# A change to a kernel

A Trainium2 kernel in raw Bass. Each change is traced through the code before it is run; then its result is given, and at the end why.

## The inputs

From the reference program:

~~~python
kernel_name = 'mk_seq_postln_d1_jaxref_r8_1f3d50'
~~~

The reference program's inputs, by name, type and shape:

~~~text
L0_attn_x: float32 [1, 2048, 128]
L0_attn_Wq: float32 [128, 1024]
L0_attn_Wk: float32 [128, 1024]
L0_attn_Wv: float32 [128, 256]
L0_attn_Wa: float32 [128, 8]
L0_attn_Wb: float32 [128, 8]
L0_attn_Wg: float32 [128, 256]
L0_attn_Wo: float32 [256, 128]
L0_attn_A_log: float32 [8]
L0_attn_dt_bias: float32 [8]
L0_attn_conv_q: float32 [1024, 4]
L0_attn_conv_k: float32 [1024, 4]
L0_attn_conv_v: float32 [256, 4]
L0_attn_o_norm_w: float32 [32]
L0_ffn_k0: bool [256, 512]
L0_ffn_k1: bool [512, 512]
L0_ffn_k2: bool [512, 128]
L0_ffn_s0: float32 []
L0_ffn_s1: float32 []
L0_ffn_s2: float32 []
~~~

## The kernel

This version passes the check below. Parts that the changes do not touch are left out, as marked.

~~~python
from contextlib import ExitStack
import concourse.bass as bass
from concourse import mybir
F32 = mybir.dt.float32
F16 = mybir.dt.float16
U8 = mybir.dt.uint8
ALU = mybir.AluOpType
ACT = mybir.ActivationFunctionType
AX = mybir.AxisListType
P = 128
C = 64
B = 32
BT = 256
TPB = BT // P
CPB = BT // C
TPG = 4
CPG = 2 * TPG
RING = 16
TAPS = 4
EPS = 1e-5
NEG = -1e30
W_SCALE = 64.0
WEIGHTS_AHEAD = 4
INV = 1 + 2 * (B - 2)
PARTS = ((0, 0), (0, 1), (1, 0))
SLOTS = 7
HEADS = (0, 4, 1, 5, 2, 6, 3, 7)
NSTEP = len(HEADS) + 1
LN_EXP = "natural_log_exp_and_others"
LN2 = 0.6931471805599453
def weave(*lists):
    at = [((k + 0.5) / len(steps), which, k) for which, steps in enumerate(lists) for k in range(len(steps))]
    return [lists[which][k] for _, which, k in sorted(at)]
def order(groups):
    batches = groups * TPG // TPB
    def project(b):
        if b >= batches:
            return []
        out = []
        for pos in range(NSTEP):
            out += [("begin", b, pos), ("proj", b, pos)]
            if pos >= 2 and pos % 2 == 0:
                out.append(("norm2", b, pos // 2 - 1))
        return out + [("logs", b, 0)]
    def project_first():
        at = [(b, 2 * p + k) for p in range(NSTEP // 2) for b in range(2) for k in range(2)]
        at += [(b, NSTEP - 1) for b in range(2)]
        out = []
        for n, (b, pos) in enumerate(at):
            out += [("begin", b, pos), ("proj", b, pos)]
            if n >= 2 and n % 2 == 0:
                out.append(("norm2", at[n - 1][0], at[n - 1][1] // 2))
        return out
    def relate(s, j):
        return [("decay", s, j), ("scores", s, 2 * j), ("scores", s, 2 * j + 1)]
    def invert(s):
        return [("invert", s, i) for i in range(1, B - 1)] + [("blocks", s, 0)]
    def keys(s, j):
        return [("keys", s, 2 * j), ("keys", s, 2 * j + 1)]
    def cross(s, j):
        return [("turn", s, j), ("cross1", s, j), ("cross2", s, j)]
    def phase(s, c):
        nxt = (s, c + 1) if c + 1 < CPG else (s + 1, 0)
        out = [("solve", s, c), ("state", s, c)]
        if nxt[0] == groups:
            return out + [("outs", s, c), ("o", s, c)]
        return out + [("read", *nxt), ("outs", s, c), ("readq", *nxt), ("o", s, c), ("gpq", *nxt)]
    def finish(s, j):
        return [(name, s, j) for name in ("rms", "gated", "turn_o", "mix", "ln1", "split", "up", "mid", "down", "ln2")]
    def part(steps, k, n):
        return steps[len(steps) * k // n:len(steps) * (k + 1) // n]
    steps = project_first() + [("cum", 0, 0), ("logs", 0, 0), ("logs", 1, 0), ("vals", 0, 0), ("vals", 1, 0)]
    for j in range(TPG):
        steps += relate(0, j)
    first = project(2) + part(project(3), 0, 4)
    steps += [("units", 0, 0)] + first[:5] + weave(invert(0), first[5:20]) + [("block", 0, j) for j in range(TPG)]
    steps += first[20:] + keys(0, 0) + [("read", 0, 0), ("readq", 0, 0), ("gpq", 0, 0)] + cross(0, 0)
    for s in range(groups):
        more = s + 1 < groups
        turns = invert(s + 1) if more else []
        for c in range(CPG):
            j, odd = c // 2, c % 2
            at = CPG * s + c + 13
            fill = [part(project(at // CPB), at % CPB, CPB)]
            if c + 1 < TPG:
                fill.append(cross(s, c + 1))
            elif more and c + 1 == CPG:
                fill.append([("block", s + 1, 0), ("block", s + 1, 1), ("block", s + 1, 2)] + cross(s + 1, 0))
            if j + 1 < TPG:
                fill.append(keys(s, j + 1)[odd:odd + 1])
            elif more:
                fill.append(keys(s + 1, 0)[odd:odd + 1])
            done = finish(s, j - 1) if j else finish(s - 1, TPG - 1) if s else []
            fill.append(part(done, odd, 2))
            if c % CPB == 0:
                fill.append([("gate", 2 * s + c // CPB, 0)])
            if more and c in (1, 2):
                fill.append(relate(s + 1, c - 1))
            elif more and c == 3:
                fill.append(relate(s + 1, 2) + relate(s + 1, 3) + [("units", s + 1, 0)])
            elif more and c in (4, 5, 6):
                fill.append(turns[(c - 4) * 11:(c - 3) * 11])
            if more and c % CPB == CPB - 1:
                fill.append([("vals", 2 * s + 2 + c // CPB, 0)])
            main = phase(s, c)
            steps += main[:1] + weave(main[1:], *[f for f in fill if f])
        if more:
            steps.append(("block", s + 1, 3))
    return steps + finish(groups - 1, TPG - 1)
def post_ln_block(nc, x, Wq, Wk, Wv, Wa, Wb, Wg, Wo, A_log, dt_bias, conv_q, conv_k, conv_v, o_norm_w,
                  k0, k1, k2, s0, s1, s2, out):
    T, D = x.shape
    H = A_log.shape[0]
    VD = Wv.shape[1] // H
    HV = H * VD
    F = k1.shape[0]
    assert D == P and Wq.shape[1] == H * P and HV == 2 * P and F == 4 * P and T % (TPG * P) == 0
    NT = T // P
    NG = NT // TPG
    NP = 2 * H + 2
    HH = H // 2
    steps = order(NG)
    ring_use, proj_use, pair_use, logs_before = {}, {}, {}, {}
    n_logs = 0
    for st in steps:
        name, s, i = st
        if name == "proj":
            proj_use[s, i] = len(proj_use)
        elif name == "norm2":
            pair_use[s, i] = len(pair_use)
            logs_before[s, i] = n_logs
        elif name == "logs":
            n_logs += 1
        if name in ("gate", "vals", "decay", "scores", "cross1", "cross2", "keys", "turn_o", "mix", "split",
                    "up", "mid", "down"):
            ring_use[st] = len(ring_use)
    ring_steps = list(ring_use)
    with ExitStack() as ctx:
        def sb(name, shape, dt=F32):
            return ctx.enter_context(nc.sbuf_tensor(name, shape, dt))
        def sem(name):
            return ctx.enter_context(nc.semaphore(name))
        bank = [ctx.enter_context(nc.psum_tensor(f"bank{i}", [P, 512], F32)) for i in range(4)]
        recur_ps = ctx.enter_context(nc.psum_tensor("recur_ps", [P, 2, 512], F32))
        bank += [recur_ps[:, 0, :], recur_ps[:, 1, :]]
        bank += [ctx.enter_context(nc.psum_tensor(f"bank{i}", [P, 512], F32)) for i in (6, 7)]
        proj_bank, ring_bank, norm_bank = bank[0:2], (bank[2], bank[3], bank[6]), bank[7]
        read_ps, solve_ps = recur_ps[:, 0, 0:P], recur_ps[:, 0, P:2 * P]
# ... lines 149 to 179 left out
        cneg = sb("cneg", [P, 2, TPB * H])
# ... lines 181 to 191 left out
        gate = sb("gate", [P, 2, TPB, HV])
        keyd = sb("keyd", [P, 2, H, P])
        state = sb("state", [P, 2, HV])
        state_g = sb("state_g", [P, HV])
        gpk = sb("gpk", [P, P])
        gpq = sb("gpq", [P, P])
# ... lines 198 to 233 left out
        scratch = nc.dram_tensor("scratch", (2, 2, P, B * B), F32, kind="Internal").ap()
# ... lines 235 to 274 left out
        NCONST = 12
        N_SMALL, N_W, N_MLP = 12, 3, 3
        def side(hh):
            return slice(C * hh, C * hh + C)
        def tile_heads(ap, tile):
            return ap[:, tile * H:(tile + 1) * H]
        def chunk_heads(ap, c):
            return ap[:, c * HH:(c + 1) * HH]
        def batch_of(b, h):
            c = CPB * b % RING
            return kq[:, c:c + CPB, h % HH, 2 * (h // HH):2 * (h // HH) + 2, :]
        def over(ap, n):
            return ap.unsqueeze(len(ap.shape)).to_broadcast(list(ap.shape) + [n])
        def norm_of(b):
            return norm_bank[:, b % 2 * 2 * TPB * H:(b % 2 + 1) * 2 * TPB * H]
        def heads(ap):
            return ap.rearrange("p (h v) -> p h v", v=VD)
        def wait_ring(eng, step):
            eng.wait_ge(ring_done, ring_use[step] + 1)
            return ring_bank[ring_use[step] % 3]
        def bank_read(step):
            name, s, i = step
            tile = TPG * s + i
            return {"gate": (gate_act, s + 1), "vals": (nv_done, s + 1), "decay": (darg_done, tile + 1),
                    "scores": (scores_done, 2 * TPG * s + i + 1), "keys": (keyd_done, 2 * TPG * s + i + 1),
                    "cross1": (z21_done, tile + 1), "cross2": (u12_done, tile + 1),
                    "turn_o": (ot_done, tile + 1), "mix": (ln_step, 3 * tile + 1), "split": (xlo_done, tile + 1),
                    "up": (h_lo, 2 * tile + 1), "mid": (h_lo, 2 * tile + 2), "down": (y_step, 3 * tile + 1)}[name]
        block = ctx.enter_context(nc.Block())
        @block.sync
        def _(sp):
# ... lines 306 to 323 left out
            for pos, h in enumerate(HEADS):
                for w, conv in enumerate((conv_k, conv_q)):
                    sp.dma_start(taps_qk[:, w, h * n:(h + 1) * n],
                                 conv.rearrange("c j -> (c j)")[h * n:(h + 1) * n].partition_broadcast(P)
                                 ).then_inc(ld_taps[2 * pos + w], 16)
            sp.dma_start(taps_v, conv_v.rearrange("c j -> (c j)").partition_broadcast(P)).then_inc(ld_taps[2 * H], 16)
            sp.dma_start(k0_raw, k0.rearrange("(a p) f -> p a f", p=P)).then_inc(ld_mlp, 16)
            sp.dma_start(k1_raw, k1.rearrange("(a p) f -> p a f", p=P)).then_inc(ld_mlp, 16)
            sp.dma_start(k2_raw, k2.rearrange("(a p) f -> p a f", p=P)).then_inc(ld_mlp, 16)
            def to_units(s, j):
                sp.wait_ge(scores_done, 2 * (TPG * s + j) + 2)
                for b in range(4):
                    u = (4 * j + b) * H
                    sp.dma_start(scratch[0, s % 2, u:u + H, :].rearrange("h (i t) -> i h t", t=B),
                                 nmat[b * B:(b + 1) * B, j, :, b % 2 * B:(b % 2 + 1) * B]).then_inc(unit_out, 16)
            for name, s, i in steps:
                if name == "scores" and i % 2:
                    to_units(s, i // 2)
                elif name == "units":
                    sp.wait_ge(unit_out, 16 * 4 * TPG * (s + 1))
                    if s == 0:
                        sp.wait_ge(mlpw_done, 2)
                    else:
                        for j in range(TPG):
                            sp.wait_ge(block_out[j], 16 * s)
                    sp.dma_start(unit[:, :, :].rearrange("p i t -> p (i t)"), scratch[0, s % 2]).then_inc(unit_in, 16)
                elif name == "blocks":
                    sp.wait_ge(inv_step, INV * (s + 1))
                    for j in range(TPG):
                        us = slice(4 * H * j, 4 * H * (j + 1))
                        sp.dma_start(scratch[1, s % 2, us], unit[us, :, :].rearrange("p i t -> p (i t)")
                                     ).then_inc(block_out[j], 16)
                elif name == "block":
                    if s >= 1:
                        sp.wait_ge(solve_done, CPG * (s - 1) + 2 * i + 2)
                    sp.wait_ge(zero_done, 1)
                    sp.wait_ge(block_out[i], 16 * (s + 1))
# ... lines 361 to 380 left out
        def _(pool):
            n_done = [0]
            def then_next(ins):
                n_done[0] += 1
                ins.then_inc(pool_done, 1)
                pool.wait_ge(pool_done, n_done[0])
            nc.gpsimd.memset(ones[:, :], 1.0)
            nc.gpsimd.memset(eps[:, :], EPS)
# ... lines 389 to 409 left out
            def clear():
                pool.wait_ge(wtap_done, NP)
                nc.gpsimd.memset(umat[:, :, :, :], 0.0).then_inc(zero_done, 1)
            def mlp_weights(part):
                if part == 0:
                    pool.wait_ge(ld_mlp, 16 * N_MLP)
                    pool.wait_ge(sgn_done, 1)
                    nc.gpsimd.tensor_scalar(w0_raw, k0_raw, 2.0, None, ALU.mult).then_inc(mlpw_step, 1)
                elif part == 1:
                    pool.wait_ge(mlpw_step, 1)
                    nc.gpsimd.tensor_tensor(w0[:, :], w0_raw[:, 0, :], w0_raw[:, 1, :], ALU.subtract
                                            ).then_inc(mlpw_step, 1)
                elif part == 2:
                    pool.wait_ge(mlpw_step, 2)
                    nc.gpsimd.tensor_scalar(w0[:, :], w0[:, :], s_work[:, 1:2], None, ALU.mult)
                    nc.gpsimd.tensor_scalar(w2[:, :, :], k2_raw, 2.0, -1.0, ALU.mult, ALU.add)
# ... lines 426 to 429 left out
                elif part < 7:
                    ks = slice(2 * (part - 5), 2 * (part - 4))
                    pool.wait_ge(mlpw_step, part - 2)
                    nc.gpsimd.tensor_scalar(w1[:, ks, :], w1[:, ks, :], s_work[:, 3:4], None, ALU.mult
                                            ).then_inc(mlpw_done, 1)
            def squares(b, pos):
                if pos == NSTEP - 1:
                    return
                pool.wait_ge(silu_done, proj_use[b, pos] + 1)
                if pair_use[b, pos // 2] > 0:
                    pool.wait_ge(n2_done, pair_use[b, pos // 2])
                src = batch_of(b, HEADS[pos]).rearrange("p n w t -> p n (w t)")
                nc.gpsimd.tensor_tensor(sq[:, pos % 2, :].rearrange("p (n t) -> p n t", t=2 * C), src, src, ALU.mult
                                        ).then_inc(sq_done, 1)
            def gates(b):
                pool.wait_ge(gate_act, b + 1)
                both = gate[:, b % 2, :, :].rearrange("p a (h v) -> p (a h) v", v=VD)
                nc.gpsimd.tensor_tensor(both, both, onw[:, :].unsqueeze(1).to_broadcast([P, 2 * H, VD]), ALU.mult
                                        ).then_inc(gate_done, 1)
            def decay(s, j):
                tile = TPG * s + j
                if tile >= 1:
                    pool.wait_ge(darg_done, tile)
                pool.wait_ge(g_done, 1)
                nc.gpsimd.tensor_tensor(g_tri[:, :, :], over(tile_heads(g, tile), C),
                                        tri[:, :].unsqueeze(1).to_broadcast([P, H, C]), ALU.mult
                                        ).then_inc(gtri_done, 1)
                b = tile // TPB
                pool.wait_ge(cneg_done, b + 1)
                if tile >= 2:
                    pool.wait_ge(scores_done, 2 * (tile - 1))
                    pool.wait_ge(dend_done, tile - 1)
                nc.gpsimd.tensor_tensor(dec[:, tile % 2], over(tile_heads(cneg[:, b % 2, :], tile % TPB), C),
                                        later[:, :].unsqueeze(1).to_broadcast([P, H, C]), ALU.add
                                        ).then_inc(dmask_done, 1)
            def stateg(c):
                if c > 0:
                    pool.wait_ge(state_done, c)
                nc.gpsimd.tensor_tensor(state_g[:, :].rearrange("p (w h v) -> p w h v", w=2, v=VD),
                                        state[:, c % 2, :].rearrange("p (w h v) -> p w h v", w=2, v=VD),
                                        over(decay_end[:, :, c * HH:(c + 1) * HH], VD), ALU.mult
                                        ).then_inc(stateg_done, 1)
            for name, s, i in steps:
                if name == "proj":
                    squares(s, i)
                    if s == 0 and i >= 1:
                        mlp_weights(i - 1)
                elif name == "cum":
                    clear()
                elif name == "gate":
                    gates(s)
                elif name == "decay":
                    decay(s, i)
                elif name == "read":
                    stateg(CPG * s + i)
        @block.scalar
        def _(act):
            nc.scalar.preload_act_table_set(LN_EXP)
# ... lines 488 to 497 left out
            def upper(i):
                act.wait_ge(wfull_done, i + 1)
                if i < NP:
                    nc.scalar.activation(w_taps[:, i, 0, :, :].rearrange("p j c -> p (j c)"), w_full[:, i % 2, :],
                                         ACT.Copy).then_inc(whi_done, 1)
                else:
                    nc.scalar.activation(wg16[:, 0, :], wg_raw, ACT.Copy).then_inc(whi_done, 1)
            for i in range(WEIGHTS_AHEAD):
                upper(i)
            def cum():
                act.wait_ge(cum_ps, 1)
                nc.scalar.preload_act_table_set(LN_EXP)
                nc.scalar.activation(decay_kq[:, :], bank[5][:, 0:P], ACT.Exp)
                nc.scalar.activation(decay_end[:, :, :], bank[6][:, 0:2 * P].rearrange("p (a n) -> p a n", a=2),
                                     ACT.Exp).then_inc(dg_done, 1)
            def proj(b, pos):
                if b == 0:
                    for i in range(WEIGHTS_AHEAD + 2 * pos, min(WEIGHTS_AHEAD + 2 * pos + 2, NP + 1)):
# ... lines 516 to 519 left out
                if pos == NSTEP - 1:
                    if b >= 2:
                        act.wait_ge(ring_done, ring_use[("vals", b - 2, 0)] + 1)
                    nc.scalar.activation(vT[:, b % 2, :, :, :], ps, ACT.Silu, scale=1 / W_SCALE).then_inc(silu_done, 1)
                    return
                if CPB * b >= RING:
                    act.wait_ge(readq_done, CPB * (b + 1) - RING)
                elif b == 2:
                    act.wait_ge(wtap_done, NP)
                nc.scalar.activation(batch_of(b, HEADS[pos]), ps, ACT.Silu, scale=1 / W_SCALE).then_inc(silu_done, 1)
            def gates(b):
                ps = wait_ring(act, ("gate", b, 0))
                if b >= 2:
                    act.wait_ge(o_ready, TPB * (b - 1))
                nc.scalar.activation(gate[:, b % 2, :, :], ps[:, :].rearrange("p (a n) -> p a n", a=2), ACT.Silu,
                                     scale=1 / W_SCALE).then_inc(gate_act, 1)
            def logs(b):
                nc.scalar.preload_act_table_set(LN_EXP)
                act.wait_ge(n2_max, b + 1)
                nc.scalar.activation(lnn[:, :, :], lnn[:, :, :], ACT.Ln).then_inc(log_done, 1)
                act.wait_ge(log_done, b + 1)
                if b >= 2:
                    act.wait_ge(nv_done, b - 1)
                if b >= 4:
                    act.wait_ge(rms_step, 3 * TPB * (b - 3))
                nc.scalar.activation(norm_k[:, b % 2, :], lnn[:, 0, :], ACT.Exp, scale=0.5)
                nc.scalar.activation(inv_q[:, b % 4, :], lnn[:, 1, :], ACT.Exp, scale=-0.5).then_inc(norms_done, 1)
            def decay(s, j):
                tile = TPG * s + j
                act.wait_ge(darg_done, tile + 1)
                nc.scalar.activation(dec[:, tile % 2], dec[:, tile % 2], ACT.Exp).then_inc(dec_done, 1)
                act.wait_ge(dec_done, tile + 1)
                if s >= 2:
                    act.wait_ge(keyd_done, 2 * TPG * (s - 1))
                nc.scalar.activation(dend[:, s % 2, j, :], dec[:, tile % 2, :, C - 1], ACT.Copy).then_inc(dend_done, 1)
# ... lines 555 to 558 left out
                    act.wait_ge(ring_done, ring_use[("cross2", (tile - 1) // TPG, (tile - 1) % TPG)] + 1)
# ... lines 560 to 563 left out
            def cross2(s, j):
                ps = wait_ring(act, ("cross2", s, j))
                for a in range(2):
                    rows = slice(C * a, C * a + B)
                    last = nc.scalar.activation(umat[rows, j, :, B:C],
                                                ps[rows, 0:HV].rearrange("p (h t) -> p h t", t=B), ACT.Copy)
                last.then_inc(u12_done, 1)
            def solve(s, i):
                c = CPG * s + i
                act.wait_ge(solve_done, c + 1)
                if c >= 1:
                    act.wait_ge(outs_done, c)
                nc.scalar.activation(sol[:, :], solve_ps, ACT.Copy).then_inc(sol_done, 1)
            def gated(s, j):
                tile = TPG * s + j
                nc.scalar.preload_act_table_set(LN_EXP)
# ... lines 580 to 582 left out
                act.wait_ge(rms_ln, tile + 1)
                nc.scalar.activation(orms[:, :], orms[:, :], ACT.Exp, scale=-0.5).then_inc(rms_done, 1)
            def turn_o(s, j):
                tile = TPG * s + j
                ps = wait_ring(act, ("turn_o", s, j))
                if tile >= 1:
                    act.wait_ge(ring_done, ring_use[("mix", (tile - 1) // TPG, (tile - 1) % TPG)] + 1)
                nc.scalar.activation(oT[:, :, :].rearrange("p w (a t) -> p w a t", a=2),
                                     ps[:, 0:HV].rearrange("p (a w t) -> p w a t", a=2, w=2), ACT.Copy
                                     ).then_inc(ot_done, 1)
            def ln1(s, j):
                tile = TPG * s + j
                nc.scalar.preload_act_table_set(LN_EXP)
                act.wait_ge(ln_step, 3 * tile + 3)
                nc.scalar.activation(rstd[:, :], mv[:, 1:2], ACT.Ln, bias=eps[:, 0:1]).then_inc(ln_ln, 1)
                act.wait_ge(ln_ln, tile + 1)
                nc.scalar.activation(rstd[:, :], rstd[:, :], ACT.Exp, scale=-0.5).then_inc(rstd_done, 1)
            def split(s, j):
                tile = TPG * s + j
                ps = wait_ring(act, ("split", s, j))
                if tile >= 1:
                    act.wait_ge(ring_done, ring_use[("up", (tile - 1) // TPG, (tile - 1) % TPG)] + 1)
                nc.scalar.activation(xh[:, 0, :], ps[:, 0:P], ACT.Copy).then_inc(xh_done, 1)
            def up(s, j):
                tile = TPG * s + j
                ps = wait_ring(act, ("up", s, j))
                if tile >= 1:
                    act.wait_ge(ring_done, ring_use[("mid", (tile - 1) // TPG, (tile - 1) % TPG)] + 1)
                nc.scalar.activation(h1[:, 0, :], ps[:, :], ACT.Relu).then_inc(h_hi, 1)
            def mid(s, j):
                tile = TPG * s + j
                ps = wait_ring(act, ("mid", s, j))
                if tile >= 1:
                    act.wait_ge(ring_done, ring_use[("down", (tile - 1) // TPG, (tile - 1) % TPG)] + 1)
                nc.scalar.activation(h2[:, 0, :], ps[:, :], ACT.Relu).then_inc(h_hi, 1)
            def ln2(s, j):
                tile = TPG * s + j
                nc.scalar.preload_act_table_set(LN_EXP)
                act.wait_ge(y_step, 3 * tile + 3)
                nc.scalar.activation(rstd[:, :], mv[:, 1:2], ACT.Ln, bias=eps[:, 0:1]).then_inc(y_ln, 1)
                act.wait_ge(y_ln, tile + 1)
                nc.scalar.activation(rstd[:, :], rstd[:, :], ACT.Exp, scale=-0.5).then_inc(y_rstd, 1)
            do = {"proj": proj, "decay": decay, "cross1": cross1, "cross2": cross2,
                  "solve": solve, "gated": gated, "turn_o": turn_o, "ln1": ln1, "split": split, "up": up, "mid": mid,
                  "ln2": ln2}
            for name, s, i in steps:
                if name == "logs":
                    logs(s)
                elif name == "cum":
                    cum()
                elif name == "gate":
                    gates(s)
                elif name in do:
                    do[name](s, i)
        @block.vector
        def _(dve):
            n_done = [0]
            def then_next(ins):
                n_done[0] += 1
                ins.then_inc(dve_done, 1)
                dve.wait_ge(dve_done, n_done[0])
# ... lines 644 to 705 left out
            then_next(vec.scalar_tensor_tensor(out=lnb_v, in0=pre_ab[:, :, HH:H], scalar=0.0,
                                               in1=lnp_ab[:, :, HH:H], op0=ALU.min, op1=ALU.subtract
                                               ))
            vec.tensor_scalar(lnb[:, :], lnb[:, :], LN2, None, ALU.add).then_inc(g_done, 1)
            def cum():
                dve.wait_ge(g_done, 1)
                dve.wait_ge(dg_done, 1)
                vec.tensor_tensor(lnb[:, :], lnb[:, :], bank[5][:, 0:P], ALU.subtract).then_inc(lnb_done, 1)
            def logs(b):
                dve.wait_ge(n2_done, pair_use[b, HH - 1] + 1)
                if b >= 1:
                    dve.wait_ge(norms_done, b)
                    dve.wait_ge(cneg_done, b)
                vec.tensor_scalar(lnn[:, :, :].rearrange("p w n -> p (w n)"), norm_of(b), 1e-12, None, ALU.max
                                  ).then_inc(n2_max, 1)
                dve.wait_ge(log_done, b + 1)
                if b >= 2:
                    dve.wait_ge(dmask_done, TPB * (b - 1))
                dve.wait_ge(lnb_done, 1)
                vec.tensor_tensor(cneg[:, b % 2, :], lnb[:, TPB * H * b:TPB * H * (b + 1)], lnn[:, 0, :], ALU.subtract
                                  ).then_inc(cneg_done, 1)
            def vals(b):
                ps = wait_ring(dve, ("vals", b, 0))
                dve.wait_ge(norms_done, b + 1)
                if b >= 2:
                    dve.wait_ge(rhs_done, CPB * (b - 1))
                at = TPB * b % TPG
                vec.tensor_tensor(nv[:, at:at + TPB, :].rearrange("p a (h v) -> p (a h) v", v=VD),
                                             ps[:, :].rearrange("p (h v) -> p h v", v=VD),
                                             over(norm_k[:, b % 2, :], VD), ALU.mult
                                             ).then_inc(nv_done, 1)
            def decay(s, j):
                tile = TPG * s + j
                ps = wait_ring(dve, ("decay", s, j))
                dve.wait_ge(dmask_done, tile + 1)
                vec.tensor_tensor(dec[:, tile % 2], ps[:, :].rearrange("p (h t) -> p h t", t=C),
                                             dec[:, tile % 2], ALU.add).then_inc(darg_done, 1)
            def scores(s, i):
                j, hh = i // 2, i % 2
                tile = TPG * s + j
                hs = slice(HH * hh, HH * hh + HH)
                ps = wait_ring(dve, ("scores", s, i))[:, :].rearrange("p (h w t) -> p h w t", w=2, t=C)
                dve.wait_ge(dec_done, tile + 1)
                if s >= 1:
                    dve.wait_ge(unit_out, 16 * 4 * TPG * s)
                    dve.wait_ge(ring_done, ring_use[("cross1", s - 1, j)] + 1)
                if tile >= SLOTS:
                    dve.wait_ge(outs_done, 2 * (tile - SLOTS) + 2)
                vec.scalar_tensor_tensor(out=nmat[:, j, hs, :], in0=ps[:, :, 0, :], scalar=-1.0,
                                         in1=dec[:, tile % 2, hs, :], op0=ALU.mult, op1=ALU.mult)
                vec.tensor_tensor(amat[:, tile % SLOTS, hs, :], ps[:, :, 1, :], dec[:, tile % 2, hs, :],
                                             ALU.mult).then_inc(scores_done, 1)
            def invert(s, i):
                base = INV * s
                if i == 1:
                    dve.wait_ge(unit_in, 16 * (s + 1))
                    vec.memset(unit[:, :, :].rearrange("p i t -> p (i t)")[:, 0:B * B:B + 1], 1.0).then_inc(inv_step, 1)
                n = B - 1 - i
                cut = prod[:, 0:i * n].rearrange("p (r t) -> p r t", t=n)
                dve.wait_ge(inv_step, base + 2 * i - 1)
                vec.tensor_tensor(cut, over(unit[:, 0:i, i], n), unit[:, i, i + 1:B].unsqueeze(1).to_broadcast([P, i, n]),
                                  ALU.mult).then_inc(inv_step, 1)
                dve.wait_ge(inv_step, base + 2 * i)
                vec.tensor_tensor(unit[:, 0:i, i + 1:B], unit[:, 0:i, i + 1:B], cut, ALU.add).then_inc(inv_step, 1)
            def turn(s, j):
                tile = TPG * s + j
                dve.wait_ge(block_in[j], 16 * 4 * (s + 1))
# ... lines 773 to 777 left out
                last.then_inc(t11_done, 1)
            def keys(s, i):
                j, hh = i // 2, i % 2
                tile = TPG * s + j
                ps = wait_ring(dve, ("keys", s, i))
                dve.wait_ge(dend_done, tile + 1)
                if tile >= 2:
                    dve.wait_ge(state_mm, 2 * (tile - 1))
                vec.tensor_tensor(keyd[:, tile % 2, HH * hh:HH * hh + HH, :],
                                             ps[:, :].rearrange("p (h k) -> p h k", k=P),
                                             over(dend[:, s % 2, j, HH * hh:HH * hh + HH], P), ALU.mult
                                             ).then_inc(keyd_done, 1)
# ... lines 790 to 800 left out
            def gate_read(s, i):
                c = CPG * s + i
                dve.wait_ge(readq_done, c + 1)
                if c >= 1:
                    dve.wait_ge(o_done, c)
                vec.tensor_tensor(heads(gpq[:, :]), heads(readq_ps), over(chunk_heads(decay_kq, c), VD), ALU.mult
                                  ).then_inc(gpq_done, 1)
            def new_state(s, i):
                c = CPG * s + i
                dve.wait_ge(state_mm, c + 1)
                dve.wait_ge(stateg_done, c + 1)
                vec.tensor_tensor(state[:, (c + 1) % 2, :].rearrange("p (w n) -> p w n", w=2), state_ps,
                                  state_g[:, :].rearrange("p (w n) -> p w n", w=2), ALU.add).then_inc(state_done, 1)
# ... lines 814 to 825 left out
            def rms(s, j):
# ... lines 827 to 838 left out
                vec.tensor_reduce(oss[:, :], heads(osq[:, :]), AX.X, ALU.add).then_inc(rms_step, 1)
            def gated(s, j):
                tile = TPG * s + j
                o = o_t[:, tile % TPG, :]
# ... lines 843 to 847 left out
            def layer_stats(src, step_sem, base):
                vec.bn_stats(stats[:, :], src).then_inc(step_sem, 1)
                dve.wait_ge(step_sem, base + 2)
                vec.bn_aggr(mv[:, :], stats[:, :]).then_inc(step_sem, 1)
            def mix(s, j):
                tile = TPG * s + j
                ps = wait_ring(dve, ("mix", s, j))
                dve.wait_ge(xres_in[tile % 2], 16 * (tile // 2 + 1))
                vec.tensor_tensor(x1[:, :], ps[:, 0:P], xres[:, tile % 2, :], ALU.add
                                             ).then_inc(ln_step, 1)
                dve.wait_ge(ln_step, 3 * tile + 1)
                layer_stats(x1[:, :], ln_step, 3 * tile)
            def ln1(s, j):
                tile = TPG * s + j
                dve.wait_ge(ln_step, 3 * tile + 3)
                dve.wait_ge(rstd_done, tile + 1)
                vec.tensor_scalar(xn[:, j % 2, :], x1[:, :], mv[:, 0:1], rstd[:, 0:1], ALU.subtract, ALU.mult
                                  ).then_inc(xn_done, 1)
            def split(s, j):
                tile = TPG * s + j
                ps = wait_ring(dve, ("split", s, j))
                dve.wait_ge(xh_done, tile + 1)
                vec.tensor_tensor(xh[:, 1, :], ps[:, 0:P], xh[:, 0, :], ALU.subtract
                                             ).then_inc(xlo_done, 1)
            def hidden(name, s, j, buf):
                ps = wait_ring(dve, (name, s, j))
                dve.wait_ge(h_hi, 2 * (TPG * s + j) + (2 if name == "mid" else 1))
                vec.scalar_tensor_tensor(out=buf[:, 1, :], in0=ps[:, :], scalar=0.0, in1=buf[:, 0, :],
                                                    op0=ALU.max, op1=ALU.subtract).then_inc(h_lo, 1)
            def down(s, j):
                tile = TPG * s + j
                ps = wait_ring(dve, ("down", s, j))
                vec.scalar_tensor_tensor(out=x3[:, :], in0=ps[:, 0:P], scalar=s_work[:, 5:6],
                                                    in1=xn[:, tile % 2, :], op0=ALU.mult, op1=ALU.add
                                                    ).then_inc(y_step, 1)
                dve.wait_ge(y_step, 3 * tile + 1)
                layer_stats(x3[:, :], y_step, 3 * tile)
            def ln2(s, j):
                tile = TPG * s + j
                dve.wait_ge(y_step, 3 * tile + 3)
                dve.wait_ge(y_rstd, tile + 1)
                if tile >= 2:
                    dve.wait_ge(stored[tile % 2], 16 * (tile // 2))
                vec.tensor_scalar(fin[:, tile % 2, :], x3[:, :], mv[:, 0:1], rstd[:, 0:1], ALU.subtract, ALU.mult
                                  ).then_inc(fin_done, 1)
            do = {"decay": decay, "scores": scores, "invert": invert, "turn": turn, "keys": keys,
                  "read": read, "gpq": gate_read, "state": new_state, "o": outputs, "rms": rms, "gated": gated, "mix": mix,
                  "ln1": ln1, "split": split, "down": down, "ln2": ln2}
            for name, s, i in steps:
                if name == "logs":
                    logs(s)
                elif name == "vals":
                    vals(s)
                elif name == "cum":
                    cum()
                elif name in ("up", "mid"):
                    hidden(name, s, i, h1 if name == "up" else h2)
                elif name in do:
                    do[name](s, i)
        @block.tensor
        def _(pe):
            mm = nc.tensor.matmul
            pe.wait_ge(consts, 1)
            for q in range(4):
                pe.wait_ge(ld_x[q], 16)
                for n in range(4):
                    last = nc.tensor.transpose(bank[q][:, n * P:(n + 1) * P], x_in[:, 4 * q + n, :], ident[:, :])
# ... lines 915 to 922 left out
            last.then_inc(z_ps, 1)
            def cum():
                pe.wait_ge(consts, 2)
                pe.wait_ge(g_done, 1)
                mm(bank[5][:, 0:P], upto, g[:, :], start=True, stop=True)
                for hh in range(2):
                    last = mm(bank[6][:, P * hh:P * (1 + hh)], in_chunk[:, hh, :], g[:, :], start=True, stop=True)
                last.then_inc(cum_ps, 1)
            def chunk_k(s, h, i):
                return kq[:, (CPG * s + i) % RING, h % HH, 1 + h // HH, :]
            def chunk_q(s, h, i):
                return kq[:, (CPG * s + i) % RING, h % HH, 3 * (h // HH), :]
            def take_ring(step):
                n = ring_use[step]
                if n >= 3:
                    pe.wait_ge(*bank_read(ring_steps[n - 3]))
                elif n == 2:
                    pe.wait_ge(dg_done, 1)
                return ring_bank[n % 3]
            def taps_of(b, pos, slot):
                for j in range(TAPS):
                    for n, (w_part, x_part) in enumerate(PARTS):
                        last = mm(proj_bank[proj_use[b, pos] % 2][:, slot * BT:(slot + 1) * BT],
                                  w_taps[:, 2 * pos + slot, w_part, j, :], x16[:, x_part, b * BT + j:(b + 1) * BT + j],
                                  start=(j == 0 and n == 0), stop=(j == TAPS - 1 and n == len(PARTS) - 1))
                return last
            def begin(b, pos):
                n = proj_use[b, pos]
                if n >= 2:
# ... lines 952 to 955 left out
                taps_of(b, pos, 0)
            def proj(b, pos):
                if b == 0:
                    pe.wait_ge(wtap_done, 2 * pos + 2)
                taps_of(b, pos, 1).then_inc(proj_done, 1)
# ... lines 961 to 981 left out
            def vals(b):
                ps = take_ring(("vals", b, 0))
                pe.wait_ge(silu_done, proj_use[b, NSTEP - 1] + 1)
                for a in range(CPB):
                    last = nc.tensor.transpose(ps[:, a * P:(a + 1) * P],
                                               vT[:, b % 2, a, :, :].rearrange("p w t -> p (w t)"), ident[:, :])
                last.then_inc(ring_done, 1)
            def decay(s, j):
                ps = take_ring(("decay", s, j))
                pe.wait_ge(gtri_done, TPG * s + j + 1)
                mm(ps[:, :], same_chunk[:, :], g_tri[:, :, :].rearrange("p h t -> p (h t)"), start=True, stop=True
                   ).then_inc(ring_done, 1)
# ... lines 994 to 1020 left out
            def keys(s, i):
                ps = take_ring(("keys", s, i))
                for h in range(HH):
                    last = nc.tensor.transpose(ps[:, h * P:(h + 1) * P],
                                               kq[:, (CPG * s + i) % RING, h, 1:3, :].rearrange("p w t -> p (w t)"), ident[:, :])
                last.then_inc(ring_done, 1)
# ... lines 1027 to 1035 left out
            def readq(s, i):
                c = CPG * s + i
                for h in range(HH):
                    for hh in range(2):
                        last = mm(readq_ps[side(hh), h * VD:(h + 1) * VD], chunk_q(s, HH * hh + h, i),
                                  state[:, c % 2, (HH * hh + h) * VD:(HH * hh + h + 1) * VD], start=True, stop=True)
                last.then_inc(readq_done, 1)
# ... lines 1043 to 1063 left out
            def outs(s, i):
# ... lines 1065 to 1071 left out
                last.then_inc(outs_done, 1)
            def turn_o(s, j):
                tile = TPG * s + j
                ps = take_ring(("turn_o", s, j))
                pe.wait_ge(o_ready, tile + 1)
                for w in range(2):
                    last = nc.tensor.transpose(ps[:, w * P:(w + 1) * P], o_t[:, tile % TPG, w * P:(w + 1) * P], ident[:, :])
                last.then_inc(ring_done, 1)
            def mix(s, j):
                tile = TPG * s + j
                ps = take_ring(("mix", s, j))
                pe.wait_ge(ot_done, tile + 1)
                for w in range(2):
                    last = mm(ps[:, 0:P], oT[:, w, :], wo[:, w, :], start=(w == 0), stop=(w == 1))
                last.then_inc(ring_done, 1)
            def split(s, j):
                ps = take_ring(("split", s, j))
                pe.wait_ge(xn_done, TPG * s + j + 1)
                nc.tensor.transpose(ps[:, 0:P], xn[:, j % 2, :], ident[:, :]).then_inc(ring_done, 1)
            def up(s, j):
                ps = take_ring(("up", s, j))
                pe.wait_ge(xlo_done, TPG * s + j + 1)
# ... lines 1094 to 1098 left out
                last.then_inc(ring_done, 1)
            def mid(s, j):
                ps = take_ring(("mid", s, j))
                pe.wait_ge(h_lo, 2 * (TPG * s + j) + 1)
# ... lines 1103 to 1106 left out
                            last = mm(ps[:, cols], w1[:, k, cols], h1[:, part, k * P:(k + 1) * P],
                                      start=(k == 0 and part == 0), stop=(k == 3 and part == 1))
                last.then_inc(ring_done, 1)
            def down(s, j):
                ps = take_ring(("down", s, j))
                pe.wait_ge(h_lo, 2 * (TPG * s + j) + 2)
                for k in range(4):
                    for part in range(2):
                        last = mm(ps[:, 0:P], h2[:, part, k * P:(k + 1) * P], w2[:, k, :],
                                  start=(k == 0 and part == 0), stop=(k == 3 and part == 1))
                last.then_inc(ring_done, 1)
            do = {"begin": begin, "proj": proj, "norm2": norm2, "decay": decay, "scores": scores,
                  "cross1": cross1, "cross2": cross2, "keys": keys, "read": read, "readq": readq, "solve": solve,
                  "state": new_state, "outs": outs, "turn_o": turn_o, "mix": mix,
                  "split": split, "up": up, "mid": mid, "down": down}
            for name, s, i in steps:
                if name == "cum":
                    cum()
                elif name == "gate":
                    gates(s)
                elif name == "vals":
                    vals(s)
                elif name in do:
                    do[name](s, i)
_NAMES = ("L0_attn_x L0_attn_Wq L0_attn_Wk L0_attn_Wv L0_attn_Wa L0_attn_Wb L0_attn_Wg L0_attn_Wo L0_attn_A_log "
          "L0_attn_dt_bias L0_attn_conv_q L0_attn_conv_k L0_attn_conv_v L0_attn_o_norm_w L0_ffn_k0 L0_ffn_k1 "
          "L0_ffn_k2 L0_ffn_s0 L0_ffn_s1 L0_ffn_s2").split()
def kernel(**inputs):
    import numpy as np
    import concourse.bacc as bacc
    from concourse.bass_utils import run_bass_kernel_spmd
    nc = bacc.Bacc("TRN2", target_bir_lowering=False, num_devices=1)
    arrays, args = {}, []
    for name in _NAMES:
# ... lines 1141 to 1146 left out
        args.append(nc.dram_tensor(f"in_{name}", a.shape, mybir.dt.from_np(a.dtype), kind="ExternalInput").ap())
    T, D = arrays["in_L0_attn_x"].shape
    args.append(nc.dram_tensor("out", (T, D), F32, kind="ExternalOutput").ap())
# ... lines 1150 to 1153 left out
~~~

## The check

Each version is built for the chip and then run in the instruction-level simulator with its race detector on. The run must end, and the outputs must be finite and agree with the reference within bounds. A version can fail by a data race, a semaphore race, a deadlock, NaN or inf, wrong values, a read of memory that it has not written, or a refusal by the build. The simulator fills memory that was never written with NaN and refuses most reads of bytes that still belong to an earlier tile.

## Change 1, to the kernel above

~~~diff
--- before.py
+++ after.py
@@ -24,89 +24,132 @@
 INV = 1 + 2 * (B - 2)
 PARTS = ((0, 0), (0, 1), (1, 0))
 SLOTS = 7
+PHASE = 15.0
 HEADS = (0, 4, 1, 5, 2, 6, 3, 7)
 NSTEP = len(HEADS) + 1
 LN_EXP = "natural_log_exp_and_others"
 LN2 = 0.6931471805599453
-def weave(*lists):
-    at = [((k + 0.5) / len(steps), which, k) for which, steps in enumerate(lists) for k in range(len(steps))]
-    return [lists[which][k] for _, which, k in sorted(at)]
+LATER = {
+    "proj": {"act": 1.6, "pool": 2.6},
+    "logs": {"dve": 1.0, "act": 1.5},
+    "decay": {"pe": 2.5, "dve": 3.5, "act": 4.5},
+    "scores": {"dve": 1.2, "sp": 2.0},
+    "gate": {"act": 1.0, "pool": 2.0},
+    "vals": {"dve": 1.0},
+    "keys": {"dve": 0.9},
+    "cross1": {"act": 0.7},
+    "cross2": {"act": 0.7},
+    "solve": {"act": 0.6},
+    "state": {"dve": 0.9},
+    "read": {"dve": 0.7},
+    "gated": {"dve": 2.2},
+    "turn_o": {"act": 0.6},
+    "mix": {"dve": 0.7},
+    "ln1": {"dve": 2.0},
+    "split": {"act": 0.5, "dve": 1.1},
+    "up": {"act": 0.8, "dve": 1.5},
+    "mid": {"act": 1.9, "dve": 2.6},
+    "down": {"dve": 0.8},
+    "ln2": {"dve": 2.0, "sp": 2.6},
+}
+FINISH = (("rms", 0.0), ("gated", 1.5), ("turn_o", 6.0), ("mix", 8.5), ("ln1", 10.5), ("split", 14.0), ("up", 16.5),
+          ("mid", 19.5), ("down", 24.0), ("ln2", 25.5))
+CHUNK = (("solve", 0, 0.0), ("state", 0, 4.0), ("read", 1, 8.0), ("outs", 0, 9.0), ("readq", 1, 9.8), ("o", 0, 10.6),
+         ("gpq", 1, 11.4))
 def order(groups):
     batches = groups * TPG // TPB
-    def project(b):
-        if b >= batches:
-            return []
-        out = []
+    out = []
+    def put(t, name, s, i):
+        out.append((t, name, s, i))
+    def project(t, b, span):
+        step = span / NSTEP
         for pos in range(NSTEP):
-            out += [("begin", b, pos), ("proj", b, pos)]
-            if pos >= 2 and pos % 2 == 0:
-                out.append(("norm2", b, pos // 2 - 1))
-        return out + [("logs", b, 0)]
-    def project_first():
-        at = [(b, 2 * p + k) for p in range(NSTEP // 2) for b in range(2) for k in range(2)]
-        at += [(b, NSTEP - 1) for b in range(2)]
-        out = []
-        for n, (b, pos) in enumerate(at):
-            out += [("begin", b, pos), ("proj", b, pos)]
-            if n >= 2 and n % 2 == 0:
-                out.append(("norm2", at[n - 1][0], at[n - 1][1] // 2))
-        return out
-    def relate(s, j):
-        return [("decay", s, j), ("scores", s, 2 * j), ("scores", s, 2 * j + 1)]
-    def invert(s):
-        return [("invert", s, i) for i in range(1, B - 1)] + [("blocks", s, 0)]
-    def keys(s, j):
-        return [("keys", s, 2 * j), ("keys", s, 2 * j + 1)]
-    def cross(s, j):
-        return [("turn", s, j), ("cross1", s, j), ("cross2", s, j)]
-    def phase(s, c):
-        nxt = (s, c + 1) if c + 1 < CPG else (s + 1, 0)
-        out = [("solve", s, c), ("state", s, c)]
-        if nxt[0] == groups:
-            return out + [("outs", s, c), ("o", s, c)]
-        return out + [("read", *nxt), ("outs", s, c), ("readq", *nxt), ("o", s, c), ("gpq", *nxt)]
-    def finish(s, j):
-        return [(name, s, j) for name in ("rms", "gated", "turn_o", "mix", "ln1", "split", "up", "mid", "down", "ln2")]
-    def part(steps, k, n):
-        return steps[len(steps) * k // n:len(steps) * (k + 1) // n]
-    steps = project_first() + [("cum", 0, 0), ("logs", 0, 0), ("logs", 1, 0), ("vals", 0, 0), ("vals", 1, 0)]
+            put(t + step * pos, "begin", b, pos)
+            put(t + step * (pos + 0.5), "proj", b, pos)
+            if pos % 2 and pos < NSTEP:
+                put(t + step * (pos + 1) + 2.5, "norm2", b, pos // 2)
+        put(t + span - 0.5, "logs", b, 0)
+        put(t + span + 3.5, "cneg", b, 0)
+    def relate(t, s, j):
+        put(t, "decay", s, j)
+        put(t + 4.0, "scores", s, 2 * j)
+        put(t + 5.0, "scores", s, 2 * j + 1)
+    def invert(t, s, span):
+        for i in range(1, B - 1):
+            put(t + span * (i - 1) / (B - 2), "invert", s, i)
+        put(t + span, "blocks", s, 0)
+    def cross(t, s, j):
+        put(t, "turn", s, j)
+        put(t + 1.2, "cross1", s, j)
+        put(t + 3.2, "cross2", s, j)
+    def finish(t, s, j, scale=1.0):
+        for name, at in FINISH:
+            put(t + at * scale, name, s, j)
+    for p in range(NSTEP // 2):
+        for b in range(2):
+            for k in range(2):
+                t = -170.0 + 3.1 * (4 * p + 2 * b + k)
+                put(t, "begin", b, 2 * p + k)
+                put(t + 1.5, "proj", b, 2 * p + k)
+            put(t + 6.0, "norm2", b, p)
+    for b in range(2):
+        put(-120.4 + 3.1 * b, "begin", b, NSTEP - 1)
+        put(-118.9 + 3.1 * b, "proj", b, NSTEP - 1)
+        put(-114.0 + 3.5 * b, "logs", b, 0)
+        put(-110.5 + 3.5 * b, "cneg", b, 0)
+        put(-106.0 + b, "vals", b, 0)
+    put(-114.5, "cum", 0, 0)
     for j in range(TPG):
-        steps += relate(0, j)
-    first = project(2) + part(project(3), 0, 4)
-    steps += [("units", 0, 0)] + first[:5] + weave(invert(0), first[5:20]) + [("block", 0, j) for j in range(TPG)]
-    steps += first[20:] + keys(0, 0) + [("read", 0, 0), ("readq", 0, 0), ("gpq", 0, 0)] + cross(0, 0)
+        relate(-109.0 + 3.0 * j, 0, j)
+    put(-92.0, "units", 0, 0)
+    project(-112.0, 2, 60.0)
+    invert(-85.0, 0, 26.0)
+    for j in range(TPG):
+        put(-58.0 + 0.1 * j, "block", 0, j)
+    for hh in range(2):
+        put(-56.0 + hh, "keys", 0, hh)
+    for k, name in enumerate(("read", "readq", "gpq")):
+        put(-54.0 + k, name, 0, 0)
+    cross(-20.0, 0, 0)
     for s in range(groups):
         more = s + 1 < groups
-        turns = invert(s + 1) if more else []
         for c in range(CPG):
+            t = PHASE * (CPG * s + c)
             j, odd = c // 2, c % 2
-            at = CPG * s + c + 13
-            fill = [part(project(at // CPB), at % CPB, CPB)]
+            for name, ahead, at in CHUNK:
+                g = CPG * s + c + ahead
+                if g < CPG * groups:
+                    put(t + at, name, g // CPG, g % CPG)
+            if j + 1 < TPG:
+                put(t + 6.0, "keys", s, 2 * j + 2 + odd)
+            elif more:
+                put(t + 6.0, "keys", s + 1, odd)
             if c + 1 < TPG:
-                fill.append(cross(s, c + 1))
-            elif more and c + 1 == CPG:
-                fill.append([("block", s + 1, 0), ("block", s + 1, 1), ("block", s + 1, 2)] + cross(s + 1, 0))
-            if j + 1 < TPG:
-                fill.append(keys(s, j + 1)[odd:odd + 1])
-            elif more:
-                fill.append(keys(s + 1, 0)[odd:odd + 1])
-            done = finish(s, j - 1) if j else finish(s - 1, TPG - 1) if s else []
-            fill.append(part(done, odd, 2))
+                cross(t + 9.0, s, c + 1)
             if c % CPB == 0:
-                fill.append([("gate", 2 * s + c // CPB, 0)])
-            if more and c in (1, 2):
-                fill.append(relate(s + 1, c - 1))
-            elif more and c == 3:
-                fill.append(relate(s + 1, 2) + relate(s + 1, 3) + [("units", s + 1, 0)])
-            elif more and c in (4, 5, 6):
-                fill.append(turns[(c - 4) * 11:(c - 3) * 11])
-            if more and c % CPB == CPB - 1:
-                fill.append([("vals", 2 * s + 2 + c // CPB, 0)])
-            main = phase(s, c)
-            steps += main[:1] + weave(main[1:], *[f for f in fill if f])
+                put(t + 3.0, "gate", 2 * s + c // CPB, 0)
+            if c % 2 and (more or c + 1 < CPG):
+                finish(t + PHASE, s, j)
+        t = PHASE * CPG * s
         if more:
-            steps.append(("block", s + 1, 3))
-    return steps + finish(groups - 1, TPG - 1)
+            relate(t + PHASE * 1 + 4, s + 1, 0)
+            relate(t + PHASE * 2 + 1, s + 1, 1)
+            relate(t + PHASE * 3 + 3.5, s + 1, 2)
+            relate(t + PHASE * 3 + 7.5, s + 1, 3)
+            put(t + PHASE * 3 + 15, "units", s + 1, 0)
+            invert(t + PHASE * 4 + 9, s + 1, 33.0)
+            for j in range(TPG - 1):
+                put(t + PHASE * 7 + 1 + 0.1 * j, "block", s + 1, j)
+            cross(t + PHASE * 7 + 9, s + 1, 0)
+            put(t + PHASE * 8 - 0.1, "block", s + 1, TPG - 1)
+            put(t + PHASE * 3 + 11, "vals", 2 * s + 2, 0)
+            put(t + PHASE * 7 + 4, "vals", 2 * s + 3, 0)
+    for b in range(3, batches):
+        project(PHASE * (4 * b - 13), b, PHASE * 4)
+    finish(PHASE * CPG * groups + 2, groups - 1, TPG - 1)
+    return out
+def program(steps, engine):
+    return [st[1:] for st in sorted(steps, key=lambda st: st[0] + LATER.get(st[1], {}).get(engine, 0.0))]
 def post_ln_block(nc, x, Wq, Wk, Wv, Wa, Wb, Wg, Wo, A_log, dt_bias, conv_q, conv_k, conv_v, o_norm_w,
                   k0, k1, k2, s0, s1, s2, out):
     T, D = x.shape
@@ -120,17 +163,15 @@
     NP = 2 * H + 2
     HH = H // 2
     steps = order(NG)
+    on_pe = program(steps, "pe")
     ring_use, proj_use, pair_use, logs_before = {}, {}, {}, {}
-    n_logs = 0
-    for st in steps:
+    for st in on_pe:
         name, s, i = st
         if name == "proj":
             proj_use[s, i] = len(proj_use)
         elif name == "norm2":
             pair_use[s, i] = len(pair_use)
-            logs_before[s, i] = n_logs
-        elif name == "logs":
-            n_logs += 1
+            logs_before[s, i] = s if s >= 2 else 0
         if name in ("gate", "vals", "decay", "scores", "cross1", "cross2", "keys", "turn_o", "mix", "split",
                     "up", "mid", "down"):
             ring_use[st] = len(ring_use)
@@ -336,7 +377,7 @@
                     u = (4 * j + b) * H
                     sp.dma_start(scratch[0, s % 2, u:u + H, :].rearrange("h (i t) -> i h t", t=B),
                                  nmat[b * B:(b + 1) * B, j, :, b % 2 * B:(b % 2 + 1) * B]).then_inc(unit_out, 16)
-            for name, s, i in steps:
+            for name, s, i in program(steps, "sp"):
                 if name == "scores" and i % 2:
                     to_units(s, i // 2)
                 elif name == "units":
@@ -469,7 +510,7 @@
                                         state[:, c % 2, :].rearrange("p (w h v) -> p w h v", w=2, v=VD),
                                         over(decay_end[:, :, c * HH:(c + 1) * HH], VD), ALU.mult
                                         ).then_inc(stateg_done, 1)
-            for name, s, i in steps:
+            for name, s, i in program(steps, "pool"):
                 if name == "proj":
                     squares(s, i)
                     if s == 0 and i >= 1:
@@ -625,7 +666,7 @@
             do = {"proj": proj, "decay": decay, "cross1": cross1, "cross2": cross2,
                   "solve": solve, "gated": gated, "turn_o": turn_o, "ln1": ln1, "split": split, "up": up, "mid": mid,
                   "ln2": ln2}
-            for name, s, i in steps:
+            for name, s, i in program(steps, "act"):
                 if name == "logs":
                     logs(s)
                 elif name == "cum":
@@ -718,6 +759,7 @@
                     dve.wait_ge(cneg_done, b)
                 vec.tensor_scalar(lnn[:, :, :].rearrange("p w n -> p (w n)"), norm_of(b), 1e-12, None, ALU.max
                                   ).then_inc(n2_max, 1)
+            def minus(b):
                 dve.wait_ge(log_done, b + 1)
                 if b >= 2:
                     dve.wait_ge(dmask_done, TPB * (b - 1))
@@ -893,9 +935,11 @@
             do = {"decay": decay, "scores": scores, "invert": invert, "turn": turn, "keys": keys,
                   "read": read, "gpq": gate_read, "state": new_state, "o": outputs, "rms": rms, "gated": gated, "mix": mix,
                   "ln1": ln1, "split": split, "down": down, "ln2": ln2}
-            for name, s, i in steps:
+            for name, s, i in program(steps, "dve"):
                 if name == "logs":
                     logs(s)
+                elif name == "cneg":
+                    minus(s)
                 elif name == "vals":
                     vals(s)
                 elif name == "cum":
@@ -1119,7 +1163,7 @@
                   "cross1": cross1, "cross2": cross2, "keys": keys, "read": read, "readq": readq, "solve": solve,
                   "state": new_state, "outs": outs, "turn_o": turn_o, "mix": mix,
                   "split": split, "up": up, "mid": mid, "down": down}
-            for name, s, i in steps:
+            for name, s, i in on_pe:
                 if name == "cum":
                     cum()
                 elif name == "gate":
~~~

### Trace

1. Hunks in order.
- Constants: `PHASE`, `LATER` (a delay per step and engine), `FINISH`, `CHUNK`; `weave` goes.
- `order` now returns timed steps, and `program` sorts them stably per engine.
- Dictionaries: `ring_use`, `proj_use`, `pair_use` come from `on_pe`; `logs_before` is `s if s >= 2 else 0`. These touch the ring banks 2, 3, 6, proj banks 0 and 1, and norm bank 7.
- SP, Pool, ACT, DVE and PE loops use their own programs.
- DVE `logs(b)` is split: the `cneg` write moves into `minus(b)`, step "cneg". It touches `lnn`, `cneg`, `n2_max`, `cneg_done`.
- No buffer, shape or operand is new.

2. Can a counter be met by the wrong step? Each kind of step gets a constant delay per engine, so its instances keep one order on all engines if their times rise. proj: -170+3.1n+1.5 for the first 18, batch 2 from -112, batch b≥3 from 60b-195 over 60. `proj_use` therefore matches the ACT and Pool orders. PE's last proj before batch 2 is at -115.8. Ring consumers wait on `ring_use[step] + 1` and PE increments in that order. Counts agree.

3. DVE `lnn`. logs 0 at -113, cneg 0 at -110.5, logs 1 at -109.5, cneg 1 at -107. For b=3: logs 45.5, cneg 48.5. `logs(b)` waits `norms_done` b and `cneg_done` b, so `lnn` is not overwritten before `minus(b-1)` and the ACT Exps finish. `minus` still waits `log_done` b+1, and `dmask_done` TPB*(b-1) guards `cneg[:, b % 2]`. Both names are written before they are read.

4. Does PE's norm2 collide with DVE `logs` in bank 7? `logs(0)` waits only pair_use[0,3]+1 = 7, while norm2(1,3) is the eighth pair. On DVE, `cum` (-114.5) still precedes logs 0 and waits `dg_done`, from ACT after `cum_ps`, which PE raises after norm2(1,3) (-117.5). For batch 2, `logs_before` is 2; for batch 3 it is 3, the count of earlier logs. norm2(2,0) sits at -96.2 and logs 1 at -109.5. The wait line in norm2 is left out; the value equals the old count for b≥2 and 0 for 0 and 1.

5. ACT `cum` (-114.5) now comes before proj(1,8) (-114.2). It waits for PE `cum`, which follows PE proj(1,8). That projection, n=17, reuses the bank of n=15, whose Silu is earlier on ACT. n=17's own Silu is not needed by PE `cum`. No cycle shows. Pool's `clear` at -114.5 follows mlp part 7 (-116.3) and waits `wtap_done`.

6. First ring uses on PE: decay(0,0) n=0 (-106.5), vals 0 n=1, vals 1 n=2 (tie at -105, inserted first), scores 0 n=3, scores 1 n=4, decay 1 n=5. n=2 takes bank 6 and waits `dg_done`. n=4 waits vals 0, which DVE runs at -105; n=5 waits vals 1 at DVE -104; DVE decay 0 is at -105.5. All lie behind waits on earlier PE work.

7. Pool in the prologue: decay(2) at -103 waits `scores_done` 2, which DVE reaches at -102.8, a backward edge. DVE until then needs PE up to -104 and Pool decay(0) only. It also waits `darg_done` 2 at -102.5, whose `dmask_done` 2 comes from Pool at -106. decay(3) at -100 waits `darg_done` 3 at -99.5; that needs Pool decay(2) and PE decay(2) at -100.5. Neither needs Pool decay(3). Closed.

8. Ring in a middle group, PE times modulo 120, the dense part: 35, 36, 36, 36, 38.5, 40.2, 42.2, 44, 46.5, 49.5, 51, 51, 52.5, 53.5, 54, 55, 56, 56.5, 57.5. mid at 49.5 is read at 52.1 and its bank is retaken at 52.5. scores at 52.5 is read at 53.7, retaken at 55. decay at 55 is read at 56, retaken at 57.5. scores at 35 is read at 36.2 while the third following step is at 36: backward. DVE work before 36.2 needs no PE step at or after 36 (DVE keys is at 36.9), so no cycle. mid at 109.5 is read at 112.1, retaken at 115.2.

9. Shared `mv`, `rstd`, `x1`, `x3`: per tile on DVE mix 9.2, ln1 12.5, down 24.8, ln2 27.5; the next tile starts 30 later, the last 32. No two tiles interleave. ACT's ln1 waits `ln_step`, raised after DVE's ln2 of the previous tile. Closed by `act.wait_ge(ln_step, 3 * tile + 3)`.

10. Rotating buffers. `nv`: vals(2) at DVE 57 waits `rhs_done` 4, chunk 3 being read at 38.7. vals(3) at 110 waits 8, chunk 7 at 98.7. `kq`: ACT proj(b,0) near 60b-190 waits readq of chunk 4b-13 at 60b-200.2. `gate[b%2]`: ACT 60b+4 waits `o_ready` 2(b-1), gated near 60b-56. `vT`: proj(b,8) at 60b-137 waits vals(b-2), before 60b-180. `nmat[:, j]`: scores(s+1) at PE 23, 35, 52.5, 56.5 follow cross1(s,j) at -4.8, 10.2, 25.2, 40.2.

11. `sq`: norm2(b,p) is at +13.3p+15.8 and Pool's next pair at +13.3p+19.3; in the prologue the pairs are 9.1 against 10.3 and 15.3 against 16.5. The order is right.

12. Inversion and blocks: the last scores reach SP at 59.5, units at 60, invert 69 to 100.9, blocks 102, block 0 to 2 near 106, turn at DVE 114. block(s+1,3) at 119.9 waits `solve_done` of chunk 7 (105). In the prologue, the last to_units is at -93 and units at -92, so `unit_out` 256 is issued first.

13. Recurrence: solve 0, state 4, read 8, outs 9, readq 9.8, o 10.6, gpq 11.4. That is the old relative order on PE and DVE, so recur banks 4 and 5 see the same interleaving. Pool's `stateg` for chunk c+1 waits `state_done` c+1 at 4.9. In the last group `g < CPG * groups` drops the absent reads, and `project` stops at `batches`.

14. begin, norm2, cross1, cross2, outs, rms, gated and the SP lines for xres and stores are partly or wholly left out; no judgement is placed on them. Riskiest is the bank retake order at 35 to 57.5, closed by `pe.wait_ge(*bank_read(ring_steps[n - 3]))` with no cycle found. No fault was found in printed lines; a pass is forecast, the residual risk being a deadlock or an order-dependent wait in unseen lines.

Verdict before the run: it passes the check (chance of passing: 86 in 100).

### Result

The version passed the check. It also gave the right result on a Trainium2 chip.

## Why change 1 passed

A near version deadlocked:

~~~text
DeadlockException: Deadlock detected!
simulate(): machine quiescent with 45 timeline(s) still parked — deadlock:
  core 0 I-1989: parked on SemWait { wait: SyncWait { sync_type: semaphore, id: 153, ant_name: Some("cneg_done"), wait_mode: sem_ge_imm, wait_value: Some(1), wait_reg: None }, receive_overhead_ns: 7 }
  core 0 I-486: parked on SemWait { wait: SyncWait { sync_type: semaphore, id: 153, ant_name: Some("cneg_done"), wait_mode: sem_ge_imm, wait_value: Some(1), wait_reg: None }, receive_overhead_ns: 35 }
[cut]
~~~

From that version to this one:

~~~diff
--- before.py
+++ after.py
@@ -96,11 +96,11 @@
         put(-120.4 + 3.1 * b, "begin", b, NSTEP - 1)
         put(-118.9 + 3.1 * b, "proj", b, NSTEP - 1)
-        put(-114.0 + 0.1 * b, "logs", b, 0)
-        put(-111.0 + 0.1 * b, "cneg", b, 0)
-        put(-110.0 + 0.1 * b, "vals", b, 0)
+        put(-114.0 + 3.5 * b, "logs", b, 0)
+        put(-110.5 + 3.5 * b, "cneg", b, 0)
+        put(-106.0 + b, "vals", b, 0)
     put(-114.5, "cum", 0, 0)
     for j in range(TPG):
         relate(-109.0 + 3.0 * j, 0, j)
-    put(-94.0, "units", 0, 0)
+    put(-92.0, "units", 0, 0)
     project(-112.0, 2, 60.0)
     invert(-85.0, 0, 26.0)
@@ -135,7 +135,7 @@
             relate(t + PHASE * 1 + 4, s + 1, 0)
             relate(t + PHASE * 2 + 1, s + 1, 1)
-            relate(t + PHASE * 3 + 0, s + 1, 2)
-            relate(t + PHASE * 3 + 5, s + 1, 3)
-            put(t + PHASE * 3 + 13, "units", s + 1, 0)
+            relate(t + PHASE * 3 + 3.5, s + 1, 2)
+            relate(t + PHASE * 3 + 7.5, s + 1, 3)
+            put(t + PHASE * 3 + 15, "units", s + 1, 0)
             invert(t + PHASE * 4 + 9, s + 1, 33.0)
             for j in range(TPG - 1):
~~~

DVE work was split. `logs(b)` still has `dve.wait_ge(cneg_done, b)`, but the increment now sits in `minus(b)`, a separately timed step on the same queue. DVE must therefore reach `minus(0)` before `logs(1)`. `put(-114.0 + 3.5 * b, "logs", b, 0)` with `put(-110.5 + 3.5 * b, "cneg", b, 0)` ensures it. With `LATER` adding 1.0 to logs on DVE, the order is logs 0 at -113, cneg 0 at -110.5, logs 1 at -109.5, cneg 1 at -107. For batch 3 onward, logs are 60 apart and cneg trails by 3.

The near version spaced both by 0.1: logs 0 at -113, logs 1 at -112.9, cneg 0 at -111. `logs(1)` waited for `cneg_done` 1, and its only source, `minus(0)`, stood behind it. The message shows two instructions parked on that value; likely one is this DVE wait and the other Pool's `pool.wait_ge(cneg_done, b + 1)` in `decay`. The rule, from code and message: an in-order queue cannot pass a wait whose increment comes later on it.

A second cycle stood in the same hunk, by count (not run alone): SP `units` at -94 waited `unit_out` 256 ahead of the last `to_units` at -93. `put(-92.0, "units", 0, 0)` puts it after.

The trace in hindsight. The forecast was right. Step 3 decided it: its times place cneg 0 (-110.5) before logs 1 (-109.5). It used the `cneg_done` wait only as protection of `lnn` and never said that swapping the two would stop DVE on itself. Step 12 closed the SP order, -93 before -92, which the near version had reversed. Step 4 depended on norm2's left-out wait, and step 14 set aside other left-out bodies; the pass settles these doubts for the simulator, and the right chip result agrees. Step 14 named ring bank retakes as riskiest; the near run points to the DVE split instead.

To carry over. When a step is split so that its increment moves to a separately scheduled step on the same in-order queue, compute the sorted position of every wait on that semaphore against its increment, especially for closely spaced prologue batches.
